# A change to a kernel

A Trainium2 kernel in raw Bass. Each change is traced through the code before it is run; then its result is given, and at the end why.

## The inputs

From the reference program:

~~~python
kernel_name = 'mk_lm_tower_d1_tok_ids768_r4_c0c599'
~~~

The reference program's inputs, by name, type and shape:

~~~text
x: int32 [16, 128]
L0_tok_word_table: float32 [50257, 192]
L0_tok_pos_table: float32 [128, 192]
L0_tok_gamma: float32 [192]
L0_tok_beta: float32 [192]
L0_attn_xpos: int32 [4, 256]
L0_attn_ln1_w: float32 [192]
L0_attn_ln1_b: float32 [192]
L0_attn_qkv1_w: float32 [576, 192]
L0_attn_qkv2_w: float32 [576, 192]
L0_attn_proj_w: float32 [192, 192]
L0_attn_proj_b: float32 [192]
L0_attn_rms_w: float32 [192]
L0_attn_lam1: float32 [1, 12, 1, 1]
L0_attn_lam2: float32 [1, 12, 1, 1]
L0_attn_ln2_w: float32 [192]
L0_attn_ln2_b: float32 [192]
L0_attn_fc1_w: float32 [768, 192]
L0_attn_fc1_b: float32 [768]
L0_attn_fc2_w: float32 [192, 768]
L0_attn_fc2_b: float32 [192]
L0_ffn_Wg: float32 [192, 8]
L0_ffn_W1: float32 [8, 192, 1024]
L0_ffn_W2: float32 [8, 512, 192]
~~~

## The kernel

This version passes the check below. Parts that the changes do not touch are left out, as marked.

~~~python
from contextlib import ExitStack
from types import SimpleNamespace
import numpy as np
import concourse.bass as bass
from concourse import mybir
ALU = mybir.AluOpType
ACT = mybir.ActivationFunctionType
AX = mybir.AxisListType
F32 = mybir.dt.float32
BF16 = mybir.dt.bfloat16
I32 = mybir.dt.int32
U32 = mybir.dt.uint32
ds = bass.ds
P = 128
B, S, V, D = 16, 128, 12564, 192
KH = D // 2
NH, HD = 12, 16
NHS = 2 * NH
G = 4
NG = B // G
GT = G * P
MLP = 4 * D
MT = MLP // P
FQK = 2 * NHS * HD
QT = FQK // P
PARTS = 3
E, TOPK, HF = 8, 2, 512
N = B * S
CAP = int(1.2 * N / E)
EROWS = 640
ECAP = TOPK * CAP
SLOT_ROWS = E * EROWS
ZERO_ROW = SLOT_ROWS
DROP_ROW = SLOT_ROWS + P
XROWS = DROP_ROW + TOPK * N
YROWS = SLOT_ROWS + P
ST = 5
LN_EPS, RMS_EPS, LAMBDA_INIT = 1e-5, 1e-6, 0.1
Q_SLOTS = (0, 1, 2, 0, 1, 0)
K_SLOTS = (0, 0, 0, 1, 1, 2)
KS = len(Q_SLOTS) * HD
KM = KS + PARTS
class Steps:
    def __init__(self, engine, sem, start=0):
        self.engine, self.sem, self.start, self.n = engine, sem, start, 0
    def mark(self, instruction):
        instruction.then_inc(self.sem, 1)
        self.n += 1
    def settle(self):
        self.engine.wait_ge(self.sem, self.start + self.n)
def over_tiles(row, n):
    return row.unsqueeze(1).broadcast_to([P, n, D])
def moments(dve, steps, stats, mean, var, t):
    me, mo = stats[:, :, 1], stats[:, :, 4]
    n = stats.shape[1]
    a, b, c = t[:, 0, 0:n], t[:, 1, 0:n], t[:, 2, 0:n]
    dve.tensor_tensor(a, me, mo, ALU.subtract)
    dve.tensor_tensor(b, me, mo, ALU.add)
    steps.mark(dve.tensor_tensor(c, stats[:, :, 2], stats[:, :, 5], ALU.add))
    steps.settle()
    dve.tensor_scalar(mean, b, 0.5, None, ALU.mult)
    steps.mark(dve.scalar_tensor_tensor(out=a, in0=a, scalar=0.25, in1=a, op0=ALU.mult, op1=ALU.mult))
    steps.settle()
    return dve.scalar_tensor_tensor(out=var, in0=c, scalar=1.0 / D, in1=a, op0=ALU.mult, op1=ALU.add)
def project_phase(nc, io, m, scratch):
    with ExitStack() as ctx:
        sb = lambda n, s, d=F32: ctx.enter_context(nc.sbuf_tensor(n, s, d))
        sem = lambda n: ctx.enter_context(nc.semaphore(n))
        ids = sb("ids", [P, B], I32)
        emb = sb("emb", [P, B, D])
        normed = sb("normed", [P, B, D])
        pos = sb("pos", [P, D])
        gamma = sb("gamma", [P, D])
        beta = sb("beta", [P, D])
        lam = sb("lam", [P, 2, NH])
        ln1 = sb("ln1", [KH, 2, 2])
        wqk = sb("wqk", [KH, 2, FQK])
        wv = sb("wv", [KH, 2, D])
        hT = sb("hT", [KH, 2, 2, GT])
        parts = sb("parts", [P, 2, PARTS, GT], BF16)
        rest = sb("rest", [P, 2, GT])
        stats = sb("statsA", [P, B, 6])
# ... lines 83 to 86 left out
        psT = ctx.enter_context(nc.psum_tensor("psTA", [P, 2, 512], F32))
        psq = ctx.enter_context(nc.psum_tensor("psq", [P, 3, 512], F32))
        psv = ctx.enter_context(nc.psum_tensor("psv", [P, 2, 512], F32))
# ... lines 90 to 102 left out
        def _(sp):
            sp.dma_start(ids[:], io.ids).then_inc(ids_in, 16)
            sp.dma_start(pos[:], io.pos).then_inc(pos_in, 16)
            for dst, src in ((gamma, io.gamma), (beta, io.beta), (m.projb, io.projb), (m.fc2b, io.fc2b)):
                sp.dma_start(dst[:], src.partition_broadcast(P)).then_inc(small_in, 16)
            sp.dma_start(lam[:, 0, :], io.lam1.partition_broadcast(P)).then_inc(small_in, 16)
            sp.dma_start(lam[:, 1, :], io.lam2.partition_broadcast(P)).then_inc(small_in, 16)
            sp.dma_start(ln1[:], io.ln1).then_inc(w_in, 16)
            w = D
            for i, (src, c) in enumerate(((io.qkv1, 0), (io.qkv2, 0), (io.qkv1, w), (io.qkv2, w))):
                sp.dma_start(wqk[:, :, i * w:(i + 1) * w],
                             src[:, c:c + w].rearrange("(k p) n -> p k n", k=2)).then_inc(w_in, 16)
            sp.dma_start(wv[:], io.qkv1[:, 2 * w:3 * w].rearrange("(k p) n -> p k n", k=2)).then_inc(w_in, 16)
            for dst, src in ((m.wproj, io.proj), (m.wfc1, io.fc1), (m.wg, io.wg)):
                sp.dma_start(dst[:], src.rearrange("(k p) n -> p k n", k=2)).then_inc(rest_in, 16)
            sp.dma_start(m.wfc2[:], io.fc2.rearrange("(k p) n -> p k n", k=MT)).then_inc(rest_in, 16)
            for dst, src in ((m.rmsw, io.rmsw), (m.ln2, io.ln2), (m.fc1b, io.fc1b)):
                sp.dma_start(dst[:], src).then_inc(rest_in, 16)
            sp.wait_ge(zeros_set, 1)
            flat = scratch.xbuf[0:SLOT_ROWS, :].rearrange("(c p r) d -> c p (r d)", p=P, r=8)
            for c in range(SLOT_ROWS // (8 * P)):
                sp.dma_start(flat[c], zeros[:]).then_inc(zeros_out, 16)
            sp.dma_start(scratch.ybuf[ZERO_ROW:ZERO_ROW + P, :], zeros[:, 0:D]).then_inc(zeros_out, 16)
            for n in range(NG * QT):
                g, j = n // QT, n % QT
                sp.wait_ge(lo_ready, n + 1)
                dst = scratch.qk[:, j * P:(j + 1) * P, g * GT:(g + 1) * GT].rearrange("c f t -> f c t")
                sp.dma_start(dst, parts[:, n % 2]).then_inc(parts_out[n % 2], 16)
            for i in range(2):
                sp.wait_ge(parts_out[i], 16 * NG * QT // 2)
            sp.wait_ge(zeros_out, 16 * (SLOT_ROWS // (8 * P) + 1))
            sp.wait_ge(rest_in, 16 * 7)
            sp.wait_ge(small_in, 16 * 6)
# ... lines 136 to 159 left out
            def add_pos(g):
                e = emb[:, g * G:(g + 1) * G, :]
                pool.wait_ge(gathered[g], 16 * G)
                pool.tensor_tensor(e, e, over_tiles(pos[:], G), ALU.add).then_inc(emb_ready, 1)
# ... lines 164 to 169 left out
            def low_part(n):
                pool.wait_ge(mid_ready, n + 1)
                pool.tensor_tensor(parts[:, n % 2, 2, :], rest[:, n % 2, :], parts[:, n % 2, 1, :],
                                   ALU.subtract).then_inc(lo_ready, 1)
# ... lines 174 to 182 left out
        def _(act):
            act.wait_ge(const_set, 1)
            def roots(g):
                T = slice(g * G, (g + 1) * G)
                act.wait_ge(var0_ready, g + 1)
                nc.scalar.activation(std0[:, T], var0[:, T], ACT.Sqrt, bias=m.eps[:, 0:1]).then_inc(std0_ready, 1)
                act.wait_ge(var1_ready, g + 1)
                nc.scalar.activation(std1[:, T], var1[:, T], ACT.Sqrt, bias=m.eps[:, 0:1]).then_inc(std1_ready, 1)
                act.wait_ge(v2_ready, g + 1)
                nc.scalar.activation(r2[:, T], v2[:, T], ACT.Sqrt, bias=m.eps[:, 0:1]).then_inc(std2_ready, 1)
            def split(n):
                act.wait_ge(qk_ready, n + 1)
                if n >= 2:
                    act.wait_ge(parts_out[n % 2], 16 * (n // 2))
                nc.scalar.activation(parts[:, n % 2, 0, :], psq[:, n % 3, :], ACT.Copy).then_inc(hi_ready, 1)
                act.wait_ge(rest_ready, n + 1)
                nc.scalar.activation(parts[:, n % 2, 1, :], rest[:, n % 2, :], ACT.Copy).then_inc(mid_ready, 1)
            roots(0)
            act.wait_ge(w_in, 16 * 6)
            for g in range(NG):
                act.wait_ge(turned, g + 1)
                if g >= 2:
                    act.wait_ge(v_ready, 2 * (g - 1))
                for k in range(2):
                    last = nc.scalar.activation(hT[:, g % 2, k, :], psT[0:KH, k, :], ACT.Identity,
                                                bias=ln1[:, 1, k:k + 1], scale=ln1[:, 0, k:k + 1])
                last.then_inc(hT_ready, 1)
                if g + 1 < NG:
                    roots(g + 1)
                for j in range(QT):
                    split(g * QT + j)
        @block.vector
        def _(dve):
            st = Steps(dve, dve_step)
            def norms(g):
                T = slice(g * G, (g + 1) * G)
# ... lines 219 to 274 left out
        def _(pe):
            pe.wait_ge(const_set, 1)
            pe.wait_ge(w_in, 16 * 6)
            def turn(g):
                pe.wait_ge(normed_ready, g + 1)
                if g:
                    pe.wait_ge(hT_ready, g)
                for k in range(2):
                    for t in range(G):
                        last = pe.transpose(psT[0:KH, k, t * P:(t + 1) * P],
                                            normed[:, g * G + t, k * KH:(k + 1) * KH], m.ident[:])
                last.then_inc(turned, 1)
            turn(0)
            for g in range(NG):
                pe.wait_ge(hT_ready, g + 1)
                for j in range(QT):
                    n = g * QT + j
                    if n >= 3:
                        pe.wait_ge(rest_ready, n - 2)
                    for k in range(2):
                        last = pe.matmul(psq[:, n % 3, :], wqk[:, k, j * P:(j + 1) * P], hT[:, g % 2, k, :],
                                         start=(k == 0), stop=(k == 1))
                    last.then_inc(qk_ready, 1)
                if g + 1 < NG:
                    turn(g + 1)
                for i in range(2):
                    if g:
                        pe.wait_ge(v_kept, 2 * (g - 1) + i + 1)
                    for t in range(2 * i, 2 * i + 2):
                        for k in range(2):
                            last = pe.matmul(psv[:, i, (t % 2) * D:(t % 2 + 1) * D], hT[:, g % 2, k, t * P:(t + 1) * P],
                                             wv[:, k, :], start=(k == 0), stop=(k == 1))
                    last.then_inc(v_ready, 1)
def attention_phase(nc, m, scratch):
    with ExitStack() as ctx:
        sb = lambda n, s, d=F32: ctx.enter_context(nc.sbuf_tensor(n, s, d))
        ps = lambda n, s, d=F32: ctx.enter_context(nc.psum_tensor(n, s, d))
        sem = lambda n: ctx.enter_context(nc.semaphore(n))
        qs = sb("qs", [P, 2, NHS, 2 * P], BF16)
        ks = sb("ks", [P, 2, NHS, 2 * P], BF16)
        ex = sb("ex", [P, 6, 512])
        vcur = sb("vcur", [P, 2, NH, 32])
        nmax = sb("nmax", [P, 2, NHS])
        nrest = sb("nrest", [P, 2, NHS])
        mparts = sb("mparts", [P, 2, PARTS, NHS], BF16)
        mT = sb("mT", [PARTS * NHS, 2, P], BF16)
        oT = sb("oTB", [P, 3, 2 * P])
        rs = sb("rs", [P, 6, 4])
        o1 = sb("o1", [P, 3, 4, HD])
        o2 = sb("o2", [P, 3, 4, HD])
        psS = ps("psS", [P, 2, 4, P])
        psE = ps("psE", [P, 2, 4, P])
        psO = ps("psO", [P, 4, 256])
        psR = ps("psR", [P, 8, P])
        psM = psR[0:PARTS * NHS, 7, 0:P // 2].bitcast(BF16)
        stacked = [sem(f"stacked{i}") for i in range(2)]
        max_in = [sem(f"max_in{i}") for i in range(4)]
        ones_set, v_cur = sem("ones_set"), sem("v_cur")
        s_ready, s_max, m_split, m_turned, mT_ready = (sem(x) for x in ("s_ready", "s_max", "m_split", "m_turned", "mT_ready"))
        st_ready, exp_ready, pv_ready, oT_ready, o_turned, o_normed = (
            sem(x) for x in ("st_ready", "exp_ready", "pv_ready", "oT_ready", "o_turned", "o_normed"))
        dve_step = sem("dve_stepB")
        block = ctx.enter_context(nc.Block())
        R = 6
        DV = 3 + 3
        def body(i, last, step):
            for c in range(4):
                step(4 * i + c, c, last and c == 3)
        def loop(engine, step):
            with engine.Fori(0, B // 4 - 1) as i:
                body(i, False, step)
            body(B // 4 - 1, True, step)
        @block.sync
        def _(sp):
            def load(pair, par):
                for dst, slots, row in ((qs, Q_SLOTS, 0), (ks, K_SLOTS, NHS * HD)):
                    for j, part in enumerate(slots):
                        src = scratch.qk[part, row:row + NHS * HD, ds(pair * 2 * P, 2 * P)]
                        sp.dma_start(dst[j * HD:(j + 1) * HD, par, :, :],
                                     src.rearrange("(h r) t -> r h t", r=HD)).then_inc(stacked[par], 16)
            def maxima(b, c, i):
                sp.wait_ge(mT_ready, b + 1)
                for t in range(PARTS):
                    sp.dma_start(qs[KS + t:KS + t + 1, c // 2, :, (c % 2) * P:(c % 2 + 1) * P],
                                 mT[t * NHS:(t + 1) * NHS, c % 2, :]).then_inc(max_in[c], 16)
            load(0, 0)
            load(1, 1)
            maxima(0, 0, 0)
            def step(b, c, end):
                if not end:
                    maxima(b + 1, (c + 1) % 4, None)
                if c % 2 == 1 and step.more:
                    sp.wait_ge(st_ready, R * (b + 1))
                    load(2 * step.i + c // 2 + 2, c // 2)
            with sp.Fori(0, B // 4 - 1) as i:
                step.i, step.more = i, True
                body(i, False, step)
            step.more = False
            body(B // 4 - 1, True, step)
        @block.gpsimd
        def _(pool):
            pool.memset(vcur[:], 1.0).then_inc(ones_set, 1)
            pool.wait_ge(ones_set, 2)
            def step(b, c, end):
                pool.wait_ge(pv_ready, b)
                pool.tensor_copy(vcur[:, c % 2, :, 0:HD],
                                 m.v[:, ds(b, 1), :].rearrange("p o (h d) -> p (o h) d", h=NH)).then_inc(v_cur, 1)
            loop(pool, step)
        @block.tensor
        def _(pe):
            def scores(b, c):
                par, T = c // 2, slice((c % 2) * P, (c % 2 + 1) * P)
                if c % 2 == 0:
                    wait_pair(c, par)
                for r in range(R):
                    if not (isinstance(b, int) and b == 0 and r < 2):
                        pe.wait_ge(s_max, b * R + r - 1)
                    for x in range(4):
                        h = 4 * r + x
                        last = pe.matmul(psS[:, r % 2, x, :], qs[0:KS, par, h, T], ks[0:KS, par, h, T],
                                         start=True, stop=True)
                    last.then_inc(s_ready, 1)
                pe.wait_ge(m_split, b + 1)
                if not (isinstance(b, int) and b == 0):
                    pe.wait_ge(o_normed, b - 1)
                pe.transpose(psM, mparts[:, c % 2, :, :].rearrange("p a h -> p (a h)"), m.identb[:]).then_inc(m_turned, 1)
            def wait_pair(c, par):
                pe.wait_ge(stacked[par], 16 * 12 * wait_pair.n)
            def step(b, c, end):
                par, T = c // 2, slice((c % 2) * P, (c % 2 + 1) * P)
                pe.wait_ge(max_in[c], 48 * (step.i + 1))
                pe.wait_ge(v_cur, b + 1)
                def values(r):
                    pe.wait_ge(exp_ready, R * b + r + 1)
                    if r == 0:
                        pe.wait_ge(oT_ready, b)
                    for x in range(2):
                        h = 2 * r + x
                        q = 32 * (h % 4)
                        last = pe.matmul(psO[q:q + 32, h // 4, :], vcur[:, c % 2, h, :],
                                         ex[:, r, x * 256:(x + 1) * 256], start=True, stop=True)
                    if r == R - 1:
                        last.then_inc(pv_ready, 1)
                for r in range(R):
                    pe.wait_ge(exp_ready, R * b + max(r - 1, 0))
                    for x in range(4):
                        h = 2 * r + x // 2 + NH * (x % 2)
                        last = pe.matmul(psE[:, r % 2, x, :], ks[0:KM, par, h, T], qs[0:KM, par, h, T],
                                         start=True, stop=True)
                    last.then_inc(st_ready, 1)
                    if r >= 1:
                        values(r - 1)
                values(R - 1)
                if not end:
                    if c == 3:
                        wait_pair.n = step.i + 2
                    else:
                        wait_pair.n = step.i + 1
                    scores(b + 1, (c + 1) % 4)
                pe.wait_ge(oT_ready, b + 1)
                if not end:
                    pe.wait_ge(mT_ready, b + 2)
                else:
                    pe.wait_ge(o_normed, b)
                for x in range(6):
                    last = pe.transpose(psR[:, x, :], oT[:, x // 2, (x % 2) * P:(x % 2 + 1) * P], m.ident[:])
                last.then_inc(o_turned, 1)
            wait_pair.n = 1
            pe.wait_ge(ones_set, 2)
            scores(0, 0)
            with pe.Fori(0, B // 4 - 1) as i:
                step.i = i
                body(i, False, step)
            step.i = B // 4 - 1
            body(B // 4 - 1, True, step)
        @block.scalar
        def _(act):
            def turn_maxima(b, c):
                act.wait_ge(m_turned, b + 1)
                nc.scalar.activation(mT[:, c % 2, :], psM, ACT.Copy).then_inc(mT_ready, 1)
            def step(b, c, end):
                for r in range(R):
                    act.wait_ge(st_ready, R * b + r + 1)
                    if r == 0:
                        act.wait_ge(pv_ready, b)
                    nc.scalar.activation(ex[:, r, :].rearrange("p (x q) -> p x q", x=4), psE[:, r % 2], ACT.Exp,
                                         scale=HD ** -0.5).then_inc(exp_ready, 1)
                act.wait_ge(pv_ready, b + 1)
                act.wait_ge(o_turned, b)
                nc.scalar.activation(oT[:], psO[:, 0:3, :], ACT.Copy).then_inc(oT_ready, 1)
                if not end:
                    turn_maxima(b + 1, (c + 1) % 4)
            turn_maxima(0, 0)
            loop(act, step)
        @block.vector
        def _(dve):
            def maxima(b, c, st):
                n, w = nmax[:, c % 2, :], nrest[:, c % 2, :]
                for r in range(R):
                    dve.wait_ge(s_ready, R * b + r + 1)
                    dve.tensor_reduce(nmax[:, c % 2, 4 * r:4 * r + 4], psS[:, r % 2], AX.X, ALU.max,
                                      negate=True).then_inc(s_max, 1)
                dve.wait_ge(s_max, R * b + R)
                st.mark(dve.tensor_copy(mparts[:, c % 2, 0, :], n))
                st.settle()
                st.mark(dve.tensor_tensor(w, n, mparts[:, c % 2, 0, :], ALU.subtract))
                st.settle()
                st.mark(dve.tensor_copy(mparts[:, c % 2, 1, :], w))
                st.settle()
                dve.tensor_tensor(mparts[:, c % 2, 2, :], w, mparts[:, c % 2, 1, :], ALU.subtract).then_inc(m_split, 1)
            def step(b, c, end):
                st = Steps(dve, dve_step, DV * b + DV // 2)
                if not end:
                    maxima(b + 1, (c + 1) % 4, st)
                dve.wait_ge(o_turned, b + 1)
                o = psR[:, 0:6, :].rearrange("p (g s) (h w) -> p g s h w", s=2, h=4)
                r4 = rs[:].rearrange("p (g s) h -> p g s h", s=2)
                st.mark(dve.reciprocal(rs[:], psR[:, 0:6, :].rearrange("p x (h w) -> p x h w", h=4)[:, :, :, HD]))
                st.settle()
                st.mark(dve.tensor_tensor(r4[:, :, 1, :], r4[:, :, 1, :], m.nlam[:].rearrange("p (g h) -> p g h", g=3), ALU.mult))
                st.settle()
                wide = lambda s: r4[:, :, s, :].unsqueeze(3).broadcast_to([P, 3, 4, HD])
                dve.tensor_tensor(o1[:], o[:, :, 0, :, 0:HD], wide(0), ALU.mult)
                st.mark(dve.tensor_tensor(o2[:], o[:, :, 1, :, 0:HD], wide(1), ALU.mult))
                st.settle()
                dve.tensor_tensor(m.o[:, ds(b, 1), :].rearrange("p o d -> p (o d)"),
                                  o1[:].rearrange("p g h d -> p (g h d)"),
                                  o2[:].rearrange("p g h d -> p (g h d)"), ALU.add).then_inc(o_normed, 1)
            dve.memset(ks[KS:P, :, :, :], 1.0).then_inc(ones_set, 1)
            maxima(0, 0, Steps(dve, dve_step))
            loop(dve, step)
def mlp_phase(nc, m):
    with ExitStack() as ctx:
        sb = lambda n, s, d=F32: ctx.enter_context(nc.sbuf_tensor(n, s, d))
        ps = lambda n, s, d=F32: ctx.enter_context(nc.psum_tensor(n, s, d))
        sem = lambda n: ctx.enter_context(nc.semaphore(n))
        staged = sb("staged", [P, 2, G, D])
        fT = sb("fT", [KH, 2, 2, GT])
        gT = sb("gT", [P, 2, MT, GT])
        stats = sb("statsC", [P, B, 6])
        small = sb("smallC", [P, 3, B])
        mv = sb("mvC", [P, 4, B])
        mean, var, std, rr = (mv[:, i, :] for i in range(4))
        psT = ps("psTC", [P, 2, 512])
        psG = ps("psG", [P, 3, 512])
        psY = ps("psY", [P, 2, 512])
        psL = ps("psL", [P, 512])
        var_ready, std_ready, staged_ready, turned, fT_ready, y_ready, y_kept, rows_ready = (
            sem(x) for x in ("var_ready", "std_ready", "staged_ready", "turnedC", "fT_ready", "y_ready", "y_kept", "rows_ready"))
        g_ready, gelu_ready, pool_step, dve_step, l_ready = (sem(x) for x in ("g_ready", "gelu_ready", "pool_stepC", "dve_stepC", "l_ready"))
        block = ctx.enter_context(nc.Block())
        ROUNDS = [(s, g) for s in range(3) for g in range(NG)]
        @block.vector
        def _(dve):
            st = Steps(dve, dve_step)
            n = 0
            for s in range(3):
                src = (m.o, m.x1, m.h0)[s]
                if s:
                    pass
                for b in range(B):
                    if s and b % G == 0:
                        dve.wait_ge(rows_ready, NG * (s - 1) + b // G + 1)
                    last = dve.bn_stats(stats[:, b, :], src[:, b, :])
                st.mark(last)
                st.settle()
                last = moments(dve, st, stats[:], mean, var, small)
                if s == 0:
                    st.mark(last)
                    st.mark(dve.tensor_tensor(std, mean, mean, ALU.mult))
                    st.settle()
                    last = dve.tensor_tensor(var, var, std, ALU.add)
                last.then_inc(var_ready, 1)
                dve.wait_ge(std_ready, s + 1)
                st.mark(dve.reciprocal(rr, std))
                st.settle()
                def stage(g):
                    k = NG * s + g
                    if k >= 2:
                        dve.wait_ge(turned, k - 1)
                    for t in range(G):
                        b = g * G + t
                        if s == 0:
                            last = dve.tensor_scalar(staged[:, k % 2, t, :], src[:, b, :], rr[:, b:b + 1], None, ALU.mult)
                        else:
                            dst = staged[:, k % 2, t, :] if s == 1 else m.xg[:, b, :]
                            last = dve.tensor_scalar(dst, src[:, b, :], mean[:, b:b + 1], rr[:, b:b + 1],
                                                     ALU.subtract, ALU.mult)
                    last.then_inc(staged_ready, 1)
                stage(0)
                for g in range(NG):
                    if g + 1 < NG:
                        stage(g + 1)
                    if s == 2:
                        continue
                    for i in range(2):
                        dve.wait_ge(y_ready, n + 1)
                        b = g * G + 2 * i
                        x = m.x1[:, b:b + 2, :]
                        dst = x if s == 0 else m.o[:, b:b + 2, :]
                        dve.tensor_tensor(dst, psY[:, i, 0:2 * D].rearrange("p (b d) -> p b d", b=2), x,
                                          ALU.add).then_inc(y_kept, 1)
                        n += 1
            dve.wait_ge(l_ready, 1)
            dve.tensor_copy(m.logits[:], psL[:, 0:B * E].rearrange("p (b e) -> p b e", e=E))
        @block.gpsimd
        def _(pool):
            st = Steps(pool, pool_step)
            for g in range(NG):
                x = m.x1[:, g * G:(g + 1) * G, :]
                pool.wait_ge(y_kept, 2 * (g + 1))
                pool.tensor_tensor(x, x, over_tiles(m.projb[:], G), ALU.add).then_inc(rows_ready, 1)
            for g in range(NG):
                h, y = m.h0[:, g * G:(g + 1) * G, :], m.o[:, g * G:(g + 1) * G, :]
                st.mark(pool.tensor_tensor(h, h, over_tiles(m.fc2b[:], G), ALU.add))
                st.settle()
                pool.wait_ge(y_kept, 2 * NG + 2 * (g + 1))
                pool.tensor_tensor(h, h, y, ALU.add).then_inc(rows_ready, 1)
        @block.scalar
        def _(act):
            for s in range(3):
                act.wait_ge(var_ready, s + 1)
                nc.scalar.activation(std, var, ACT.Sqrt, bias=m.eps[:, 1:2] if s == 0 else m.eps[:, 0:1]).then_inc(std_ready, 1)
                for g in range(NG):
                    k = NG * s + g
                    act.wait_ge(turned, k + 1)
                    if k >= 2:
                        act.wait_ge(y_ready, 2 * (k - 1) if k - 2 < 2 * NG else 4 * NG + k - 2 * NG - 1)
                    for h in range(2):
                        src, dst = psT[0:KH, h, :], fT[:, k % 2, h, :]
                        if s == 0:
                            last = nc.scalar.activation(dst, src, ACT.Identity, scale=m.rmsw[:, h:h + 1])
                        elif s == 1:
                            last = nc.scalar.activation(dst, src, ACT.Identity, bias=m.ln2[:, 1, h:h + 1], scale=m.ln2[:, 0, h:h + 1])
                        else:
                            last = nc.scalar.activation(dst, src, ACT.Identity)
                    last.then_inc(fT_ready, 1)
                    if s == 1:
                        for j in range(MT):
                            n = g * MT + j
                            act.wait_ge(g_ready, n + 1)
                            if j == 0 and g >= 2:
                                act.wait_ge(y_ready, 2 * NG + 2 * (g - 1))
                            nc.scalar.activation(gT[:, g % 2, j, :], psG[:, n % 3, :], ACT.Gelu,
                                                 bias=m.fc1b[:, j:j + 1]).then_inc(gelu_ready, 1)
        @block.tensor
        def _(pe):
            def turn(k):
# ... lines 623 to 626 left out
                for h in range(2):
                    for t in range(G):
                        src = staged[:, k % 2, t, :] if s < 2 else m.xg[:, g * G + t, :]
                        last = pe.transpose(psT[0:KH, h, t * P:(t + 1) * P], src[:, h * KH:(h + 1) * KH], m.ident[:])
                last.then_inc(turned, 1)
            n = 0
            turn(0)
            for k, (s, g) in enumerate(ROUNDS):
# ... lines 635 to 646 left out
                if s == 2:
# ... lines 648 to 653 left out
                    if g == NG - 1:
                        pe.wait_ge(y_ready, 4 * NG + NG)
                        pe.nop().then_inc(l_ready, 1)
                    continue
                if s == 1:
                    pe.wait_ge(gelu_ready, MT * (g + 1))
                for i in range(2):
                    if n >= 2:
                        pe.wait_ge(y_kept, n - 1)
                    for t in range(2 * i, 2 * i + 2):
                        out = psY[:, i, (t % 2) * D:(t % 2 + 1) * D]
                        T = slice(t * P, (t + 1) * P)
                        if s == 0:
                            for h in range(2):
                                last = pe.matmul(out, fT[:, k % 2, h, T], m.wproj[:, h, :], start=(h == 0), stop=(h == 1))
                        else:
                            for j in range(MT):
                                last = pe.matmul(out, gT[:, g % 2, j, T], m.wfc2[:, j, :], start=(j == 0), stop=(j == MT - 1))
# ... lines 672 to 675 left out
def route_phase(nc, m, scratch):
    with ExitStack() as ctx:
        sb = lambda n, s, d=F32: ctx.enter_context(nc.sbuf_tensor(n, s, d))
        sem = lambda n: ctx.enter_context(nc.semaphore(n))
# ... lines 680 to 695 left out
        psC = ctx.enter_context(nc.psum_tensor("psC", [P, TOPK, B, E], F32))
        lane_set, hot_ready, counted, gap_ready, exp_ready, send_ready, sent = (
            sem(x) for x in ("lane_set", "hot_ready", "counted", "gap_ready", "exp_readyD", "send_ready", "sent"))
        dve_step = sem("dve_stepD")
        block = ctx.enter_context(nc.Block())
        @block.gpsimd
        def _(pool):
            pool.iota(lane[:], pattern=[[0, TOPK * B], [1, E]], base=0, channel_multiplier=0,
                      allow_small_or_imprecise_dtypes=True).then_inc(lane_set, 1)
            pool.iota(alt[:], pattern=[[1, TOPK * B]], base=0, channel_multiplier=0,
                      allow_small_or_imprecise_dtypes=True).then_inc(lane_set, 1)
            pool.iota(gone[:], pattern=[[P, TOPK * B]], base=DROP_ROW, channel_multiplier=1,
                      allow_small_or_imprecise_dtypes=True).then_inc(lane_set, 1)
            pool.wait_ge(send_ready, 1)
            for k in range(TOPK):
                for b in range(B):
                    pool.indirect_dma_start(
                        out=scratch.xbuf, out_offset=bass.IndirectOffsetOnAxis(ap=send[:, k, b:b + 1], axis=0),
                        in_=m.xg[:, b, :], in_offset=None).then_inc(sent, 16)
            pool.wait_ge(sent, 16 * TOPK * B)
        @block.scalar
        def _(act):
            act.wait_ge(gap_ready, 1)
            nc.scalar.activation(e1[:], den[:], ACT.Exp).then_inc(exp_ready, 1)
        @block.tensor
        def _(pe):
            pe.wait_ge(hot_ready, 1)
            pe.matmul(psC[:], m.before[:], hotb[:], start=True, stop=False, skip_group_check=True)
            for d in range(1, B):
                last = pe.matmul(psC[:, :, d:B, :], m.ones[:], hotb[:, :, 0:B - d, :], start=False,
                                 stop=(d == B - 1), skip_group_check=True)
            last.then_inc(counted, 1)
        @block.vector
        def _(dve):
            st = Steps(dve, dve_step)
            for b in range(B):
                last = dve.max(best[:, b, :], m.logits[:, b, :])
            st.mark(last)
            st.settle()
            for b in range(B):
                last = dve.max_index(besti[:, b, :], best[:, b, :], m.logits[:, b, :])
            st.mark(last)
            st.settle()
            for k in range(TOPK):
                last = dve.tensor_copy(chosen[:, k, :], besti[:, :, k])
            st.mark(last)
            st.mark(dve.tensor_tensor(den[:], best[:, :, 1], best[:, :, 0], ALU.subtract))
            st.settle()
            dve.nop().then_inc(gap_ready, 1)
            dve.wait_ge(lane_set, 3)
            for k in range(TOPK):
                last = dve.tensor_tensor(hot[:, k], lane[:, k], chosen[:, k, :].unsqueeze(2).broadcast_to([P, B, E]),
                                         ALU.is_equal)
            st.mark(last)
            st.settle()
            dve.tensor_copy(hotb[:], hot[:]).then_inc(hot_ready, 1)
            dve.wait_ge(exp_ready, 1)
            st.mark(dve.tensor_scalar(den[:], e1[:], 1.0, None, ALU.add))
            st.settle()
            st.mark(dve.reciprocal(m.gate[:, 0, :], den[:]))
            st.settle()
            st.mark(dve.tensor_tensor(m.gate[:, 1, :], m.gate[:, 0, :], e1[:], ALU.mult))
            dve.wait_ge(counted, 1)
            st.mark(dve.tensor_tensor(picked[:], hot[:], psC[:], ALU.mult))
            st.settle()
            st.mark(dve.tensor_reduce(place[:], picked[:], AX.X, ALU.add))
            st.settle()
            st.mark(dve.tensor_scalar(keep[:], place[:], float(CAP), None, ALU.is_lt))
            st.mark(dve.scalar_tensor_tensor(out=row[:], in0=chosen[:], scalar=float(EROWS), in1=place[:],
                                             op0=ALU.mult, op1=ALU.add))
            st.settle()
            st.mark(dve.tensor_scalar(row[:, 1, :], row[:, 1, :], float(CAP), None, ALU.add))
            st.mark(dve.tensor_tensor(m.gate[:], m.gate[:], keep[:], ALU.mult))
            st.settle()
            st.mark(dve.tensor_tensor(t1[:], row[:], gone[:], ALU.subtract))
            st.mark(dve.tensor_scalar(alt[:], row[:], -float(ZERO_ROW), None, ALU.add))
            st.settle()
            st.mark(dve.tensor_tensor(t1[:], t1[:], keep[:], ALU.mult))
            st.mark(dve.tensor_tensor(alt[:], alt[:], keep[:], ALU.mult))
            st.settle()
            dve.tensor_tensor(send[:], t1[:], gone[:], ALU.add).then_inc(send_ready, 1)
            dve.tensor_scalar(m.fetch[:], alt[:], float(ZERO_ROW), None, ALU.add)
def expert_phase(nc, io, m, scratch):
    with ExitStack() as ctx:
        sb = lambda n, s, d=F32: ctx.enter_context(nc.sbuf_tensor(n, s, d))
        ps = lambda n, s, d=F32: ctx.enter_context(nc.psum_tensor(n, s, d))
        sem = lambda n: ctx.enter_context(nc.semaphore(n))
        w1 = sb("w1", [KH, 2, 2, 2 * HF])
        w2 = sb("w2", [P, 2, HF // P, D])
        rows = sb("rows", [P, 2, ST, D])
        xT = sb("xT", [KH, 2, 2, EROWS])
        silu = sb("silu", [P, 2, CAP])
        act_ = sb("act_", [P, 2, HF // P, EROWS])
        y = sb("y", [P, 2, ST, D])
        psT = ps("psTE", [P, 2, 512])
        psU = ps("psU", [P, 4, 512])
        psY = ps("psYE", [P, 2, 512])
        w_in = [sem(f"w_inE{i}") for i in range(2)]
        rows_in = [sem(f"rows_in{i}") for i in range(2)]
        y_out = [sem(f"y_out{i}") for i in range(2)]
        turned, xT_ready, up_ready, silu_ready, act_ready, down_ready, y_kept = (
            sem(x) for x in ("turnedE", "xT_ready", "up_ready", "silu_ready", "act_ready", "down_ready", "y_keptE"))
        act_zeroed = sem("act_zeroed")
        block = ctx.enter_context(nc.Block())
        HT = HF // P
        UPS = HT * TOPK
        def loop(engine, step):
            with engine.Fori(0, E // 2) as i:
                for c in range(2):
                    step(2 * i + c, c, i)
        @block.sync
        def _(sp):
            def load(e, c):
                sp.dma_start(rows[:, c], scratch.xbuf[ds(e * EROWS, EROWS), :].rearrange("(t p) d -> p t d", p=P)).then_inc(rows_in[c], 16)
                sp.dma_start(w1[:, c], io.w1[ds(e * D, D), :].rearrange("(k p) n -> p k n", k=2)).then_inc(w_in[c], 16)
                sp.dma_start(w2[:, c], io.w2[ds(e * HF, HF), :].rearrange("(k p) n -> p k n", k=HT)).then_inc(w_in[c], 16)
            load(0, 0)
            load(1, 1)
            def step(e, c, i, more):
                sp.wait_ge(y_kept, ST * (e + 1))
                sp.dma_start(scratch.ybuf[ds(e * EROWS, EROWS), :].rearrange("(t p) d -> p t d", p=P),
                             y[:, c]).then_inc(y_out[c], 16)
                if more:
                    load(e + 2, c)
            with sp.Fori(0, E // 2 - 1) as i:
                for c in range(2):
                    step(2 * i + c, c, i, True)
            for c in range(2):
                step(E - 2 + c, c, E // 2 - 1, False)
                sp.wait_ge(y_out[c], 16 * (E // 2))
        @block.tensor
        def _(pe):
            def step(e, c, i):
                pe.wait_ge(rows_in[c], 16 * (i + 1))
                for t in range(ST):
                    pe.wait_ge(xT_ready, ST * e + max(t - 1, 0))
                    for h in range(2):
                        last = pe.transpose(psT[0:KH, t % 2, h * P:(h + 1) * P], rows[:, c, t, h * KH:(h + 1) * KH], m.ident[:])
                    last.then_inc(turned, 1)
                pe.wait_ge(w_in[c], 32 * (i + 1))
                pe.wait_ge(xT_ready, ST * (e + 1))
                for u in range(UPS):
                    j, k = u // TOPK, u % TOPK
                    T = slice(k * CAP, (k + 1) * CAP)
                    if u >= 2:
                        pe.wait_ge(act_ready, UPS * e + u - 1)
                    else:
                        pe.wait_ge(act_ready, UPS * e)
                    for half in range(2):
                        col = half * HF + j * P
                        for h in range(2):
                            last = pe.matmul(psU[:, 2 * (u % 2) + half, 0:CAP], w1[:, c, h, col:col + P], xT[:, c, h, T],
                                             start=(h == 0), stop=(h == 1))
                    last.then_inc(up_ready, 1)
                pe.wait_ge(act_ready, UPS * (e + 1))
                for t in range(ST):
                    if t >= 2:
                        pe.wait_ge(y_kept, ST * e + t - 1)
                    else:
                        pe.wait_ge(y_kept, ST * e)
                    for j in range(HT):
                        last = pe.matmul(psY[:, t % 2, 0:D], act_[:, c, j, t * P:(t + 1) * P], w2[:, c, j, :],
                                         start=(j == 0), stop=(j == HT - 1))
                    last.then_inc(down_ready, 1)
            pe.wait_ge(act_zeroed, 1)
            loop(pe, step)
        @block.scalar
        def _(act):
            def step(e, c, i):
                for u in range(UPS):
                    act.wait_ge(up_ready, UPS * e + u + 1)
                    if u >= 2:
                        act.wait_ge(act_ready, UPS * e + u - 1)
                    else:
                        act.wait_ge(act_ready, UPS * e)
                    nc.scalar.activation(silu[:, u % 2, :], psU[:, 2 * (u % 2) + 1, 0:CAP], ACT.Silu).then_inc(silu_ready, 1)
                act.wait_ge(y_out[c], 16 * i)
                for t in range(ST):
                    act.wait_ge(down_ready, ST * e + t + 1)
                    nc.scalar.activation(y[:, c, t, :], psY[:, t % 2, 0:D], ACT.Copy).then_inc(y_kept, 1)
            loop(act, step)
        @block.gpsimd
        def _(pool):
            pool.memset(act_[:, :, :, ECAP:EROWS], 0.0).then_inc(act_zeroed, 1)
        @block.vector
        def _(dve):
            def step(e, c, i):
                for t in range(ST):
                    dve.wait_ge(turned, ST * e + t + 1)
                    dve.tensor_copy(xT[:, c, :, t * P:(t + 1) * P],
                                    psT[0:KH, t % 2, 0:2 * P].rearrange("p (h q) -> p h q", h=2)).then_inc(xT_ready, 1)
                for u in range(UPS):
                    j, k = u // TOPK, u % TOPK
                    dve.wait_ge(silu_ready, UPS * e + u + 1)
                    dve.tensor_tensor(act_[:, c, j, k * CAP:(k + 1) * CAP], psU[:, 2 * (u % 2), 0:CAP], silu[:, u % 2, :],
                                      ALU.mult).then_inc(act_ready, 1)
            loop(dve, step)
def combine_phase(nc, m, scratch, out):
    with ExitStack() as ctx:
        sem = lambda n: ctx.enter_context(nc.semaphore(n))
        back = ctx.enter_context(nc.sbuf_tensor("back", [P, TOPK, B, D], F32))
        fetched = [sem(f"fetched{b}") for b in range(B)]
        first, done, stored = sem("first"), sem("done"), sem("stored")
        block = ctx.enter_context(nc.Block())
        @block.gpsimd
        def _(pool):
            for b in range(B):
                for k in range(TOPK):
                    pool.indirect_dma_start(
                        out=back[:, k, b, :], out_offset=None, in_=scratch.ybuf,
                        in_offset=bass.IndirectOffsetOnAxis(ap=m.fetch[:, k, b:b + 1], axis=0)).then_inc(fetched[b], 16)
        @block.vector
        def _(dve):
            for b in range(B):
                dve.wait_ge(fetched[b], 16 * TOPK)
                h = m.h0[:, b, :]
                dve.scalar_tensor_tensor(out=h, in0=back[:, 0, b, :], scalar=m.gate[:, 0, b:b + 1], in1=h,
                                         op0=ALU.mult, op1=ALU.add).then_inc(first, 1)
                dve.wait_ge(first, b + 1)
                dve.scalar_tensor_tensor(out=h, in0=back[:, 1, b, :], scalar=m.gate[:, 1, b:b + 1], in1=h,
                                         op0=ALU.mult, op1=ALU.add).then_inc(done, 1)
        @block.sync
        def _(sp):
            for g in range(NG):
                sp.wait_ge(done, G * (g + 1))
                T = slice(g * G, (g + 1) * G)
                sp.dma_start(out[T].rearrange("b p d -> p b d"), m.h0[:, T, :]).then_inc(stored, 16)
            sp.wait_ge(stored, 16 * NG)
def build(nc, io, out):
    scratch = SimpleNamespace(
        qk=nc.dram_tensor("qk_parts", (PARTS, FQK, N), BF16, kind="Internal").ap(),
        xbuf=nc.dram_tensor("slots_in", (XROWS, D), F32, kind="Internal").ap(),
        ybuf=nc.dram_tensor("slots_out", (YROWS, D), F32, kind="Internal").ap(),
    )
    with ExitStack() as ctx:
        def sb(n, s, d=F32):
            return ctx.enter_context(nc.sbuf_tensor(n, s, d))
# ... lines 933 to 947 left out
def kernel(**inputs):
# ... lines 949 to 966 left out
    for name, x in laid.items():
        x = np.ascontiguousarray(x)
        arrays[f"in_{name}"] = x
        io[name] = nc.dram_tensor(f"in_{name}", x.shape, mybir.dt.from_np(x.dtype), kind="ExternalInput").ap()
    out = nc.dram_tensor("out", (B, S, D), F32, kind="ExternalOutput").ap()
# ... lines 972 to 975 left out
~~~

## The check

Each version is built for the chip and then run in the instruction-level simulator with its race detector on. The run must end, and the outputs must be finite and agree with the reference within bounds. A version can fail by a data race, a semaphore race, a deadlock, NaN or inf, wrong values, a read of memory that it has not written, or a refusal by the build. The simulator fills memory that was never written with NaN and refuses most reads of bytes that still belong to an earlier tile. The race detector takes semaphore waits and drains, with what follows from them, as order. Queue order serves between TensorE's matmuls and transposes, except in the row-tile case below; on another engine it does not order a compute instruction's write after an earlier compute instruction's read, whatever the distance. It also counts as data races, when nothing orders them, two engines on one PSUM bank and 32-partition quadrant, reads included; two matmuls from different row tiles of one tiling mode into one bank and quadrant; and two Pool instructions in which different Q7 cores both read or both write the same 16 partitions, the cores being counted from each operand's start partition. A wait on an engine's compute instruction covers its earlier compute instructions. Most reads of SBUF or PSUM bytes last written under another tensor's name are refused, padding included.

## Change 1, to the kernel above

~~~diff
--- before.py
+++ after.py
@@ -40,6 +40,9 @@
 K_SLOTS = (0, 0, 0, 1, 1, 2)
 KS = len(Q_SLOTS) * HD
 KM = KS + PARTS
+def credit(engine, *sems):
+    for sem in sems:
+        engine.nop().then_inc(sem, 1)
 class Steps:
     def __init__(self, engine, sem, start=0):
         self.engine, self.sem, self.start, self.n = engine, sem, start, 0
@@ -374,9 +377,9 @@
         @block.gpsimd
         def _(pool):
             pool.memset(vcur[:], 1.0).then_inc(ones_set, 1)
-            pool.wait_ge(ones_set, 2)
+            pool.wait_ge(ones_set, 1)
             def step(b, c, end):
-                pool.wait_ge(pv_ready, b)
+                pool.wait_ge(pv_ready, b + 1)
                 pool.tensor_copy(vcur[:, c % 2, :, 0:HD],
                                  m.v[:, ds(b, 1), :].rearrange("p o (h d) -> p (o h) d", h=NH)).then_inc(v_cur, 1)
             loop(pool, step)
@@ -396,7 +399,7 @@
                     last.then_inc(s_ready, 1)
                 pe.wait_ge(m_split, b + 1)
                 if not (isinstance(b, int) and b == 0):
-                    pe.wait_ge(o_normed, b - 1)
+                    pe.wait_ge(o_normed, b)
                 pe.transpose(psM, mparts[:, c % 2, :, :].rearrange("p a h -> p (a h)"), m.identb[:]).then_inc(m_turned, 1)
             def wait_pair(c, par):
                 pe.wait_ge(stacked[par], 16 * 12 * wait_pair.n)
@@ -405,9 +408,9 @@
                 pe.wait_ge(max_in[c], 48 * (step.i + 1))
                 pe.wait_ge(v_cur, b + 1)
                 def values(r):
-                    pe.wait_ge(exp_ready, R * b + r + 1)
+                    pe.wait_ge(exp_ready, R * b + r + 2)
                     if r == 0:
-                        pe.wait_ge(oT_ready, b)
+                        pe.wait_ge(oT_ready, b + 1)
                     for x in range(2):
                         h = 2 * r + x
                         q = 32 * (h % 4)
@@ -416,7 +419,7 @@
                     if r == R - 1:
                         last.then_inc(pv_ready, 1)
                 for r in range(R):
-                    pe.wait_ge(exp_ready, R * b + max(r - 1, 0))
+                    pe.wait_ge(exp_ready, R * b + max(r, 1))
                     for x in range(4):
                         h = 2 * r + x // 2 + NH * (x % 2)
                         last = pe.matmul(psE[:, r % 2, x, :], ks[0:KM, par, h, T], qs[0:KM, par, h, T],
@@ -431,15 +434,16 @@
                     else:
                         wait_pair.n = step.i + 1
                     scores(b + 1, (c + 1) % 4)
-                pe.wait_ge(oT_ready, b + 1)
+                pe.wait_ge(oT_ready, b + 2)
                 if not end:
                     pe.wait_ge(mT_ready, b + 2)
                 else:
-                    pe.wait_ge(o_normed, b)
+                    pe.wait_ge(o_normed, b + 1)
                 for x in range(6):
                     last = pe.transpose(psR[:, x, :], oT[:, x // 2, (x % 2) * P:(x % 2 + 1) * P], m.ident[:])
                 last.then_inc(o_turned, 1)
             wait_pair.n = 1
+            credit(pe, pv_ready, o_turned)
             pe.wait_ge(ones_set, 2)
             scores(0, 0)
             with pe.Fori(0, B // 4 - 1) as i:
@@ -456,14 +460,15 @@
                 for r in range(R):
                     act.wait_ge(st_ready, R * b + r + 1)
                     if r == 0:
-                        act.wait_ge(pv_ready, b)
+                        act.wait_ge(pv_ready, b + 1)
                     nc.scalar.activation(ex[:, r, :].rearrange("p (x q) -> p x q", x=4), psE[:, r % 2], ACT.Exp,
                                          scale=HD ** -0.5).then_inc(exp_ready, 1)
-                act.wait_ge(pv_ready, b + 1)
-                act.wait_ge(o_turned, b)
+                act.wait_ge(pv_ready, b + 2)
+                act.wait_ge(o_turned, b + 1)
                 nc.scalar.activation(oT[:], psO[:, 0:3, :], ACT.Copy).then_inc(oT_ready, 1)
                 if not end:
                     turn_maxima(b + 1, (c + 1) % 4)
+            credit(act, exp_ready, oT_ready)
             turn_maxima(0, 0)
             loop(act, step)
         @block.vector
@@ -486,7 +491,7 @@
                 st = Steps(dve, dve_step, DV * b + DV // 2)
                 if not end:
                     maxima(b + 1, (c + 1) % 4, st)
-                dve.wait_ge(o_turned, b + 1)
+                dve.wait_ge(o_turned, b + 2)
                 o = psR[:, 0:6, :].rearrange("p (g s) (h w) -> p g s h w", s=2, h=4)
                 r4 = rs[:].rearrange("p (g s) h -> p g s h", s=2)
                 st.mark(dve.reciprocal(rs[:], psR[:, 0:6, :].rearrange("p x (h w) -> p x h w", h=4)[:, :, :, HD]))
@@ -501,6 +506,7 @@
                                   o1[:].rearrange("p g h d -> p (g h d)"),
                                   o2[:].rearrange("p g h d -> p (g h d)"), ALU.add).then_inc(o_normed, 1)
             dve.memset(ks[KS:P, :, :, :], 1.0).then_inc(ones_set, 1)
+            credit(dve, o_normed)
             maxima(0, 0, Steps(dve, dve_step))
             loop(dve, step)
 def mlp_phase(nc, m):
@@ -795,7 +801,7 @@
         y_out = [sem(f"y_out{i}") for i in range(2)]
         turned, xT_ready, up_ready, silu_ready, act_ready, down_ready, y_kept = (
             sem(x) for x in ("turnedE", "xT_ready", "up_ready", "silu_ready", "act_ready", "down_ready", "y_keptE"))
-        act_zeroed = sem("act_zeroed")
+        act_zeroed, y_free = sem("act_zeroed"), sem("y_free")
         block = ctx.enter_context(nc.Block())
         HT = HF // P
         UPS = HT * TOPK
@@ -809,50 +815,46 @@
                 sp.dma_start(rows[:, c], scratch.xbuf[ds(e * EROWS, EROWS), :].rearrange("(t p) d -> p t d", p=P)).then_inc(rows_in[c], 16)
                 sp.dma_start(w1[:, c], io.w1[ds(e * D, D), :].rearrange("(k p) n -> p k n", k=2)).then_inc(w_in[c], 16)
                 sp.dma_start(w2[:, c], io.w2[ds(e * HF, HF), :].rearrange("(k p) n -> p k n", k=HT)).then_inc(w_in[c], 16)
+            credit(sp, y_free, y_free)
             load(0, 0)
             load(1, 1)
             def step(e, c, i, more):
-                sp.wait_ge(y_kept, ST * (e + 1))
+                sp.wait_ge(y_kept, ST * (e + 1) + 1)
                 sp.dma_start(scratch.ybuf[ds(e * EROWS, EROWS), :].rearrange("(t p) d -> p t d", p=P),
                              y[:, c]).then_inc(y_out[c], 16)
                 if more:
                     load(e + 2, c)
+                sp.wait_ge(y_out[c], 16 * (i + 1))
+                sp.nop().then_inc(y_free, 1)
             with sp.Fori(0, E // 2 - 1) as i:
                 for c in range(2):
                     step(2 * i + c, c, i, True)
             for c in range(2):
                 step(E - 2 + c, c, E // 2 - 1, False)
-                sp.wait_ge(y_out[c], 16 * (E // 2))
         @block.tensor
         def _(pe):
             def step(e, c, i):
                 pe.wait_ge(rows_in[c], 16 * (i + 1))
                 for t in range(ST):
-                    pe.wait_ge(xT_ready, ST * e + max(t - 1, 0))
+                    pe.wait_ge(xT_ready, ST * e + max(t, 1))
                     for h in range(2):
                         last = pe.transpose(psT[0:KH, t % 2, h * P:(h + 1) * P], rows[:, c, t, h * KH:(h + 1) * KH], m.ident[:])
                     last.then_inc(turned, 1)
                 pe.wait_ge(w_in[c], 32 * (i + 1))
-                pe.wait_ge(xT_ready, ST * (e + 1))
+                pe.wait_ge(xT_ready, ST * (e + 1) + 1)
                 for u in range(UPS):
                     j, k = u // TOPK, u % TOPK
                     T = slice(k * CAP, (k + 1) * CAP)
-                    if u >= 2:
-                        pe.wait_ge(act_ready, UPS * e + u - 1)
-                    else:
-                        pe.wait_ge(act_ready, UPS * e)
+                    pe.wait_ge(act_ready, UPS * e + max(u, 1))
                     for half in range(2):
                         col = half * HF + j * P
                         for h in range(2):
                             last = pe.matmul(psU[:, 2 * (u % 2) + half, 0:CAP], w1[:, c, h, col:col + P], xT[:, c, h, T],
                                              start=(h == 0), stop=(h == 1))
                     last.then_inc(up_ready, 1)
-                pe.wait_ge(act_ready, UPS * (e + 1))
+                pe.wait_ge(act_ready, UPS * (e + 1) + 1)
                 for t in range(ST):
-                    if t >= 2:
-                        pe.wait_ge(y_kept, ST * e + t - 1)
-                    else:
-                        pe.wait_ge(y_kept, ST * e)
+                    pe.wait_ge(y_kept, ST * e + max(t, 1))
                     for j in range(HT):
                         last = pe.matmul(psY[:, t % 2, 0:D], act_[:, c, j, t * P:(t + 1) * P], w2[:, c, j, :],
                                          start=(j == 0), stop=(j == HT - 1))
@@ -864,15 +866,13 @@
             def step(e, c, i):
                 for u in range(UPS):
                     act.wait_ge(up_ready, UPS * e + u + 1)
-                    if u >= 2:
-                        act.wait_ge(act_ready, UPS * e + u - 1)
-                    else:
-                        act.wait_ge(act_ready, UPS * e)
+                    act.wait_ge(act_ready, UPS * e + max(u, 1))
                     nc.scalar.activation(silu[:, u % 2, :], psU[:, 2 * (u % 2) + 1, 0:CAP], ACT.Silu).then_inc(silu_ready, 1)
-                act.wait_ge(y_out[c], 16 * i)
+                act.wait_ge(y_free, e + 1)
                 for t in range(ST):
                     act.wait_ge(down_ready, ST * e + t + 1)
                     nc.scalar.activation(y[:, c, t, :], psY[:, t % 2, 0:D], ACT.Copy).then_inc(y_kept, 1)
+            credit(act, y_kept)
             loop(act, step)
         @block.gpsimd
         def _(pool):
@@ -889,6 +889,7 @@
                     dve.wait_ge(silu_ready, UPS * e + u + 1)
                     dve.tensor_tensor(act_[:, c, j, k * CAP:(k + 1) * CAP], psU[:, 2 * (u % 2), 0:CAP], silu[:, u % 2, :],
                                       ALU.mult).then_inc(act_ready, 1)
+            credit(dve, xT_ready, act_ready)
             loop(dve, step)
 def combine_phase(nc, m, scratch, out):
     with ExitStack() as ctx:
~~~

### Trace

1. Hunks in order.
- `credit` is new: one `engine.nop().then_inc(sem, 1)` per semaphore.
- Attention, pool: `ones_set` wait 2 becomes 1, `pv_ready` wait b becomes b+1 (buffer `vcur`).
- Attention, PE: waits on `o_normed`, `exp_ready` and `oT_ready` rise by one; credits to `pv_ready`, `o_turned` (buffers `ex`, `psE`, `psO`, `psR`, `oT`).
- Attention, ACT: waits on `pv_ready`, `o_turned` rise; credits to `exp_ready`, `oT_ready`.
- Attention, DVE: `o_turned` wait rises; credit to `o_normed` after the `ks` memset.
- Expert: new semaphore `y_free`, two SP credits, an increment per step after a `y_out` wait; the tail `y_out` wait goes.
- Expert: `y_kept`, `xT_ready`, `act_ready` waits rise by one; credits on ACT and DVE; the ACT wait on `y_out` becomes one on `y_free`.

2. Is a credit nop a legal, ordered increment? The Trainium skill's PSUM page says a nop runs on the sequencer and does not wait for earlier engine work to complete. Here each credit stands for a free slot at the start, not for finished work, so early firing does no harm. In the attention phase DVE's credit follows the `ks` memset, but it raises `o_normed`, and no reader takes `o_normed` as evidence about `ks`.

3. Pool hunk, first trip. The lines are `pool.memset(vcur[:], 1.0).then_inc(ones_set, 1)`, then `pool.wait_ge(ones_set, 1)`, then for b=0 `pool.wait_ge(pv_ready, 1)` and the `tensor_copy` into `vcur[:, 0, :, 0:HD]`. The other writer of `ones_set` is `dve.memset(ks[KS:P, :, :, :], 1.0).then_inc(ones_set, 1)`. Which increment meets the wait of 1? There are two, from two engines, and nothing orders one before the other: DVE has no wait before its memset, nor has Pool.
If Pool's memset finishes first, the value 1 comes from Pool. If DVE's finishes first, it comes from DVE, and Pool passes while its own memset may be in flight. The old threshold of 2 was the sum of both increments, so there was only one way to meet it.

4. Does another line close that ambiguity? The next Pool wait is `pv_ready` >= 1, and that is met at once by the PE nop in `credit(pe, pv_ready, o_turned)`, which stands before PE's own `pe.wait_ge(ones_set, 2)`. So `pv_ready` brings no knowledge of either memset. Does Pool's queue order close it? Both Pool instructions start at partition 0, so each core serves its own 16 partitions in both, and the data overwrite may be harmless. The semaphore wait itself stays open: an increment from DVE is unordered with a wait whose threshold either increment reaches. PE's wait of 2 is a total and is sound.

5. `pv_ready` counts. PE gives 1 credit, then one per b at `values(5)`. ACT at r=0 waits b+1: b=0 needs 1 (the credit), b=7 needs 8 (the credit plus b=0..6), b=15 needs 16. The `oT` copy waits b+2, so step b's own values must be finished. Pool's b+1 means step b-1 finished. All equal the old meaning.

6. `exp_ready` counts. Credit 1, then 6 per b. `values(r)` waits 6b+r+2, the old 6b+r+1 plus one. The `psE` writer waits 6b+max(r,1): r=0 and r=1 give 6b+1, r=2 gives 6b+2, r=5 gives 6b+5. The old form plus one is max(r-1,0)+1 = max(r,1), the same numbers. For r=2, bank 0 of `psE` was read by exponential r=0, which is the count 6b+2. Closed.

7. `oT_ready`, `o_turned`, `o_normed`. `values(0)` waits `oT_ready` b+1, that is the copy of step b-1. The output transposes wait b+2, the copy of step b. ACT's copy waits `o_turned` b+1 and DVE's reciprocal b+2. In `scores` called with b', `o_normed` >= b' means outputs up to b'-2, the old b'-1 plus the credit; the end branch b+1 at b=15 asks 16, which is the credit plus b=0..14. No waiter on these semaphores was missed: a search of the printed phase finds only those edited. Each has increments from one engine only.

8. Expert `xT_ready` and `act_ready`. t=0,1 wait 5e+1, t=2 waits 5e+2, t=4 waits 5e+4; the full wait is 5(e+1)+1. `max(u, 1)` gives 8e+1 for u=0,1 and 8e+u above, the old u-1 plus one. Both credits come from DVE, which makes all the other increments. ACT's `silu` wait is the same formula. These hold.

9. `y_kept`. ACT credits 1; SP waits 5(e+1)+1, so e=0 asks 6, which is the credit and five copies. PE's t=0,1 ask 5e+1 and t=4 asks 5e+4. One engine increments it.

10. `y_free` and a possible cycle. SP credits 2. ACT waits e+1: e=0 and 1 pass on credits; e=2 needs 3, which SP's step 0 gives after `sp.wait_ge(y_out[0], 16)`. Step 0 waits only for `y_kept` 6, which needs nothing from e=2. `load(2, 0)` is issued before the completion wait, so no cycle forms through loads. The nop follows a wait on the full DMA count, so the `y` read is finished when ACT overwrites the half. The last steps e=6,7 wait `y_out[c]` 64, which replaces the removed tail wait. Sound.

11. Weighing. The credit scheme is a uniform shift and its counts agree everywhere traced; the slot accounting in the expert phase also closes. The one threshold that falls is Pool's `ones_set` wait, where 1 can be supplied by Pool's or DVE's memset and neither is ordered first. This is in the code on every schedule. A data race between memset and copy on Pool is the weaker second candidate, since same-core queue order may serve there. The forecast is a semaphore race on `ones_set`.

Verdict before the run: it fails with a semaphore race (chance of passing: 7 in 100).

### Result

The version failed with a semaphore race.

~~~text
SemaphoreRace: Pool (I-1069) waits for semaphore $142 ones_set >= 1, which can be met by Pool (I-1066) (incremented it to 1) and also by DVE (I-2203) (incremented it to 2): on hardware the wait may pass after either.
~~~

## Trying a fix

Step 3 found it: the wait `ones_set >= 1` is Pool I-1069; Pool I-1066 is the `vcur` memset, raising it to 1, and DVE I-2203 the `ks` memset, raising it to 2. This lowered threshold carries no credit, so the fix tried is to return to the total of 2.

~~~diff
--- before.py
+++ after.py
@@ -378,5 +378,5 @@
         def _(pool):
             pool.memset(vcur[:], 1.0).then_inc(ones_set, 1)
-            pool.wait_ge(ones_set, 1)
+            pool.wait_ge(ones_set, 2)
             def step(b, c, end):
                 pool.wait_ge(pv_ready, b + 1)
~~~

With 2, both memsets are needed in either order, so no increment is left over and Pool's own memset is finished before its first copy into `vcur`. DVE issues its memset without a wait, so no deadlock arises. Every credited semaphore keeps one incrementing engine and a shift of one, and `y_free` starts at two. The remaining risk is a miscounted credit or a fault in the expert phase hidden by the first stop; the recounts make that small. Chance of passing: 91 in 100.

The patched version passed the check.

The pass confirms that the restored total ends the semaphore race and that the change's credits and counts hold in the simulator; the patched version was not run on a chip. The patch cures the fault. It takes back one line of the change and gives up an overlap: Pool's first copy again waits for DVE's `ks` memset, whose data Pool does not read. `y_free` is a new semaphore with two starting credits, so the "shift of one" does not describe it.

## Why change 1 failed

The rule comes from the message and the check: a wait that either of two unordered increments can meet is a semaphore race, whichever one arrives first in the simulated run. Before the change the threshold equalled the sum of both increments, so no increment stood outside the count, and passing the wait showed that Pool's own memset was complete.

On a chip, passing on DVE's increment could leave Pool's memset unfinished. The copy has start partition 0, as the memset has, so each core serves the same partitions in both, and the GPSIMD page says a core starts its next instruction after finishing its share. Neither the code nor the message shows whether a core's earlier writes always land before its later ones, so harm is unclear; not run.

The trace in hindsight. The forecast was right. Steps 3 and 4 decided it and hold. Step 7's `oT_ready` counts stand when recounted: the credit plus copies 0 to b-1 make b+1, and plus copy b make b+2. Its `o_normed` count also holds: the credit plus outputs 0 to b'-2 make b'. The patched version keeps the credits and counts of steps 5 to 10, so its pass settles those doubts for the simulator. The second candidate of step 11, the Pool memset and copy, is closed there by `pool.wait_ge(ones_set, 2)`, which cannot pass before Pool's memset is finished.

To carry over. When a change lowers a wait threshold on a semaphore that two engines increment, check whether either increment alone now meets it, and whether the increment that is not counted is ordered after the counted one or after the wait; a wait for the full total had only one way to be met.
